# A change to a kernel

A Trainium2 kernel in raw Bass. Each change is traced through the code before it is run; then its result is given, and at the end why.

## The inputs

From the reference program:

~~~python
kernel_name = 'mk_macaron_d1_jaxref_r4_28c420'
~~~

The reference program's inputs, by name, type and shape:

~~~text
L0_attn_x: float32 [1, 4096, 256]
L0_attn_Wk: float32 [256, 256]
L0_attn_Wq: float32 [256, 256]
L0_attn_Wv: float32 [256, 256]
L0_attn_Wo: float32 [256, 256]
L0_attn_bo: float32 [256]
L0_attn_kln_g: float32 [16]
L0_attn_kln_b: float32 [16]
L0_attn_qln_g: float32 [16]
L0_attn_qln_b: float32 [16]
L0_ffn_base_W: float32 [256, 256]
L0_ffn_base_b: float32 [256]
L0_ffn_shared_A: float32 [16, 256]
L0_ffn_shared_B: float32 [256, 16]
L0_ffn_routed_A: float32 [6, 16, 256]
L0_ffn_routed_B: float32 [6, 256, 16]
L0_ffn_router_W: float32 [6, 256]
L0_ffn_router_b: float32 [6]
~~~

## The kernel

This version passes the check below. Parts that the changes do not touch are left out, as marked.

~~~python
import concourse.bass as bass
from concourse import mybir
from contextlib import ExitStack
import math
F32 = mybir.dt.float32
F16 = mybir.dt.float16
BF16 = mybir.dt.bfloat16
I32 = mybir.dt.int32
ALU = mybir.AluOpType
ACTF = mybir.ActivationFunctionType
AX = mybir.AxisListType
T, D = 4096, 256
P = 128
NT = T // P
NH, HS = 16, 16
NE, R = 6, 16
NR = (NE + 1) * R
NA = NR + NE
EPS = 1e-5
CH = 512
NC = T // CH
TC = CH // P
GH = 4
NG = NH // GH
VL = HS + 1
HR = 64
PARTS = (0, 0, 1), (0, 1, 0)
SH = 3 * HS
SHIFT = 256.0
NEG = -1e30
SAFE = 60.0
SCALE = float(D) ** -0.25
SLOTS = 3
RING = 5
XS = 4
ACC, SIDE = 6, 7
START_BANKS = (7, 5, 4, 3)
NW = 7
BLOCKS = (0, 2, 1, 3)
FETCH = 8 * 16
FLAG_STEPS = 7
MAGIC = float(0x5F3759DF)
LOG2E = 1.4426950408889634
LN2 = 0.6931471805599453
def attention_units():
    units, batches = [], []
    for c in range(NC):
        d = TC * c
        for g in range(NG):
            kinds = [([(d, 0, CH, 0)], [slice(0, 8, 4)]), ([(d + 1, P, 3 * P, 0), (d + 3, 3 * P, P, 3 * P)], [slice(0, 8, 4), slice(3, 8, 4)]),
                     (None, [slice(0, 8, 2)])]
            kinds += [([(j, 0, CH, 0)], None) for j in range(d)]
            for i, (rows, masked) in enumerate(kinds):
                first = len(units)
                if rows is None:
                    units.append((c, g, [(GH * g + k, d + 2, 2 * P, 2 * P, k % 2, k // 2 * 2 * P) for k in range(GH)], masked))
                else:
                    for pair in range(GH // 2):
                        units.append((c, g, [(GH * g + 2 * pair + k, j, q0, w, k, col) for j, q0, w, col in rows for k in range(2)], masked))
                batches.append((c, g, list(range(first, len(units))), masked is not None, i == 0, i == len(kinds) - 1))
    return units, batches
UNITS, BATCHES = attention_units()
NU = len(UNITS)
BATCH_OF = {u: b for b, batch in enumerate(BATCHES) for u in batch[2]}
UNIT0 = [min(u for u in range(NU) if UNITS[u][0] == c) for c in range(NC)] + [NU]
GROUP_UNITS = {(c, g): [u for u in range(NU) if UNITS[u][:2] == (c, g)] for c in range(NC) for g in range(NG)}
MASKED = [sum(UNITS[v][3] is not None for v in range(u + 1)) for u in range(NU)]
GROUP_END = {b: NG * batch[0] + batch[1] for b, batch in enumerate(BATCHES) if batch[5]}
LAST_BATCH = {k: b for b, k in GROUP_END.items()}
def front(f, ln, c):
    for k in range(3):
        yield 1.7, f"moments{ln}", (c, k)
    for a in range(2):
        yield 0.8, f"scale{ln}", (c, a)
    for a in range(2):
        yield 1.5, f"turn{ln}", (c, a)
    yield 2, f"inner{f}", c
    for k in range(6):
        yield 1.2, f"route{f}", (c, k)
    yield 1.5, f"weigh{f}", c
    yield 1.5, f"turnin{f}", c
    for a in range(2):
        yield 2.5, f"outer{f}", (c, a)
def prepare(c):
    for k in range(3):
        yield 1.7, "moments1", (c, k)
    for a in range(2):
        yield 0.8, "scale1", (c, a)
    for a in range(2):
        yield 1.5, "turn1", (c, a)
    yield 0, "addbo", c
    if c == 0:
        yield 0, "balance", 0
    tiles = range(TC * c, TC * (c + 1))
    for n in tiles:
        yield 1.8, "qk", n
        if n > tiles[0]:
            yield 0.7, "squares", n - 1
        yield 0.3, "square", n
    yield 1.8, "value", (c, 0)
    yield 0.7, "squares", tiles[-1]
    for k in range(3):
        yield 1.3, "roots", (c, k)
    yield 1.8, "value", (c, 1)
    for n in tiles:
        yield 0.7, "norm", n
    for b in BLOCKS:
        yield 2.5, "heads", (c, b)
def tail(c):
    for stage in ("turnout", "projout"):
        for a in range(2):
            yield 1.5, stage, (c, a)
    yield from front(1, 2, c)
    yield 0, "load", c + XS
def spread(items, first, last):
    items = list(items)
    total = sum(w for w, _, _ in items)
    at, steps = 0.0, {}
    for w, stage, n in items:
        steps.setdefault(first + int(at / total * max(last - first, 1)), []).append((stage, n))
        at += w
    return steps
def startup():
    after = {("scale0", (0, 1)): [("sizes", 0)], ("turn0", (0, 1)): [("weight", 0)], ("route0", (0, 5)): [("weight", 1), ("weight", 2)],
             ("turnin0", 0): [("sizes", 1)], ("outer0", (0, 1)): [("weight", 3), ("weight", 4), ("weight", 5), ("weight", 6)]}
    for _, stage, n in front(0, 0, 0):
        yield stage, n
        yield from after.get((stage, n), [])
def together(*lists):
    steps = [spread(items, 0, 400) for items in lists]
    for k in range(401):
        for s in steps:
            yield from s.get(k, [])
def schedule():
    yield from startup()
    for stage, n in together(prepare(0), front(0, 0, 1)):
        yield stage, n
        if stage == "heads" and n[1] in (2, 3):
            for g in range(2):
                yield "fetch", (0, 2 * (n[1] - 2) + g)
    yield "scores", 0
    yield "scores", 1
    side = {}
    for c in range(NC):
        lists = []
        if c + 1 < NC:
            lists.append(spread(prepare(c + 1), UNIT0[c], max(UNIT0[c + 1] - 12, UNIT0[c] + 6)))
        if c + 2 < NC:
            lists.append(spread(front(0, 0, c + 2), UNIT0[c], UNIT0[c + 1] - 2))
        if c >= 1:
            lists.append(spread(tail(c - 1), UNIT0[c] + 4, UNIT0[c + 1] - 1))
        for u in range(UNIT0[c], UNIT0[c + 1]):
            side[u] = [q for steps in lists for q in steps.get(u, [])]
    values, groups, scored, split = [], [], set(), set()
    fetches = [(c, g) for c in range(1, NC) for g in range(NG)]
    def scores(u):
        yield "scores", u
        c, g = UNITS[u][:2]
        if u == GROUP_UNITS[c, g][-1]:
            scored.add((c, g))
    def fetch_ready():
        while fetches and (fetches[0][0] - 1, fetches[0][1]) in scored and (fetches[0][0], fetches[0][1] // 2) in split:
            yield "fetch", fetches.pop(0)
    for u in range(NU):
        yield "exp", u
        if UNITS[u][3] is not None:
            yield "mask", u
        if u + 2 < NU:
# ... lines 169 to 171 left out
        if BATCHES[b][2][-1] == u:
            values.append((u + (2 if BATCHES[b][3] else 1), b))
        if groups and groups[0][0] <= u:
            yield "divide", groups.pop(0)[1]
        while values and values[0][0] <= u:
            b = values.pop(0)[1]
            yield "values", b
# ... lines 179 to 181 left out
        for stage, n in side[u]:
            yield stage, n
            if stage == "heads" and n[1] >= 2:
                split.add((n[0], n[1] - 2))
                yield from fetch_ready()
# ... lines 187 to 193 left out
    for _, stage, n in tail(NC - 1):
        yield stage, n
ORDER = list(schedule())
def general_order(c):
    if c == 0:
        yield from startup()
    else:
        for _, stage, n in front(0, 0, c):
            yield stage, n
    for _, stage, n in prepare(c):
        yield stage, n
BANK_STAGES = ("sizes", "turn0", "turn1", "turn2", "inner0", "inner1", "turnin0", "turnin1", "outer0", "outer1", "qk", "value", "heads",
               "divide", "turnout", "projout")
SPLIT_STAGES = ("turn0", "turn1", "turn2", "turnin0", "turnin1", "turnout")
def on_scalar(stage, n):
    if stage == "turn0":
        return n[0] <= 3
    if stage == "turnin0":
        return n <= 3
    if stage in ("turn1", "value"):
        return n[0] <= 2
    return stage == "qk" and n // TC <= 2
class Step:
    def __init__(self, sem):
        self.sem, self.n = sem, 0
    def up(self):
        self.n += 1
        return self.sem, 1
    def at(self):
        return self.sem, self.n
class Pass:
    def __init__(self, name, semaphore, order, banks, scalar, x, x_in):
        def s(q):
            return semaphore(f"{name}_{q}")
# ... lines 228 to 236 left out
        self.parts_out = [s(f"parts_out{b}") for b in range(4)]
        self.k_in = [[s(f"k_in{c}_{i}") for i in range(2)] for c in range(NC)]
        self.q_in = [s(f"q_in{g}") for g in range(NG)]
        self.use, self.bank, self.done, self.last, self.scalar, self.high = {}, {}, {}, {}, scalar, {}
        held, count, rotate = {}, {self.read: 0, self.read_act: 0}, True
        for stage, n in order:
# ... lines 243 to 253 left out
def heads(t_):
    return t_.rearrange("p (h c) -> p h c", c=HS)
def build(nc, ap, out, always_general=False):
    ctx = ExitStack()
    with ctx:
        def sb(name, shape, dt=F32):
            return ctx.enter_context(nc.sbuf_tensor(name, shape, dt))
        def semaphore(name):
            return ctx.enter_context(nc.semaphore(name))
        parts_d = nc.dram_tensor("parts_d", [2, 2, NH * HS, T], F16, kind="Internal").ap()
        shift_d = nc.dram_tensor("shift_d", [2, NH, T], F16, kind="Internal").ap()
        gains_d = nc.dram_tensor("gains_d", [4, P], F32, kind="Internal").ap()
        x_all = sb("x", [P, XS, TC, D])
        keys = sb("keys", [P, NH // 2, T], F16)
# ... lines 268 to 282 left out
        hT = [area[q][0:NR + 1, 0:CH].bitcast(F16).rearrange("p (s t) -> p s t", s=2) for q in (0, 2)]
        h4 = [area[q][:, CH:CH + TC * (NR + 1)].rearrange("p (n c) -> p n c", n=TC) for q in (0, 2)]
        qn = area[1][:, :].rearrange("p (n c) -> p n c", n=TC)
        xnT = [sb(f"xnT{i}", [P, 2, 2, CH], F16) for i in range(3)]
        turners = xnT[2][:, :, :, :].rearrange("p s a t -> p (s a t)").bitcast(F32).rearrange("p (k c) -> p k c", c=P)
        ones_sq = turners[:, NW, :]
        centring = area[2][:, 0:P]
        sq = sb("sq", [P, CH])
        qT = (sq, sb("qT", [P, CH]))
        split = sb("split", [P, 2, 4, CH], F16)
        oT = sb("oT", [P, CH])
        att = sb("att", [P, TC, D])
        ones = oT[0:2, 0:CH // 2].bitcast(F16)
        zeros = att[0:2 * NH, :, :].rearrange("p n d -> p (n d)").bitcast(F16)
        ident = sb("ident", [P, P])
# ... lines 298 to 307 left out
        woT = sb("woT", [P, 2, 2, D], F16)
        sums = sb("sums", [P, 8])
        wf = sb("wf", [P, 4])
        wi = sb("wi", [P, 4], I32)
# ... lines 312 to 317 left out
        gains = sb("gains", [P, 4])
        gain_rows = sb("gain_rows", [1, 4, HS])
        absg = sb("absg", [P, 4])
        size = sb("size", [P, 2])
        expo = sb("expo", [P, 2], I32)
        scaled = sb("scaled", [P, 4])
        bound = sb("bound", [1, 16])
        flag = sb("flag", [1, 1], I32)
        st = [sb(f"st{i}", [P, TC, 6]) for i in range(3)]
        mv = [sb(f"mv{i}", [P, TC, 2]) for i in range(3)]
        rstd = [sb(f"rstd{i}", [P, TC]) for i in range(3)]
        var = [sb(f"var{i}", [P, 2, TC]) for i in range(3)]
        lg, ex, fr, fp, rank = ([sb(f"{q}{f}", [P, TC, NE]) for f in range(2)] for q in ("lg", "ex", "fr", "fp", "rank"))
        ip = [sb(f"ip{f}", [P, TC, NE], I32) for f in range(2)]
        wt = [sb(f"wt{f}", [P, TC, NE + 1]) for f in range(2)]
        gt, eq = ([sb(f"{q}{f}", [P, TC, NE, NE], BF16) for f in range(2)] for q in ("gt", "eq"))
        r3 = [sb(f"r3{f}", [P, 4, TC]) for f in range(2)]
        ss = sb("ss", [P, TC, 2 * NH])
        inv = sb("inv", [P, TC, 2 * NH])
        tmp = sb("tmp", [P, TC, 2 * NH])
        den = sb("den", [P, TC, GH])
        ps = ctx.enter_context(nc.psum_tensor("ps", [P, 8 * CH], F32))
        def bank(b, n=1):
            return ps[:, b * CH:(b + n) * CH]
        x_in = [semaphore(f"x_in{c}") for c in range(NC)]
        out_done = [semaphore(f"out_done{c}") for c in range(NC)]
        W_IN = [semaphore(f"w_in{k}") for k in range(NW)]
        W_NEED = [48, 16, 16 * (NE + 3), 16, 16, 16, 16]
        gains_in, rows_in, vec_in, gains_out = (semaphore(q) for q in ("gains_in", "rows_in", "vec_in", "gains_out"))
        sums_zero, sums_ok = semaphore("sums_zero"), semaphore("sums_ok")
        ones_in, shift_in = semaphore("ones_in"), semaphore("shift_in")
        const, zeroed, bnd, bnd_root = (semaphore(q) for q in ("const", "zeroed", "bnd", "bnd_root"))
        gen_in, gen_mm, gen_max, gen_tr, gen_copy, gen_out = (semaphore(q) for q in (
            "gen_in", "gen_mm", "gen_max", "gen_tr", "gen_copy", "gen_out"))
        s_ok, exp_ok, mask_ok, pv, acc_read, bo_ok = (semaphore(q) for q in ("s_ok", "exp_ok", "mask_ok", "pv", "acc_read", "bo_ok"))
        def x_main(c):
            return x_all[:, c % XS, :, :]
        main = Pass("m", semaphore, ORDER, START_BANKS, on_scalar, x_main, lambda c: (x_in[c], 16))
        gen = Pass("g", semaphore, [q for c in range(NC) for q in general_order(c)], (SIDE,), lambda *_: False, lambda c: xg,
                   lambda c: (gen_in, 16 * (c + 1)))
        out_v = out[0].rearrange("(n p) d -> p n d", p=P)
        x_v = ap["x"][0].rearrange("(n p) d -> p n d", p=P)
        NCONST = 20
        gen_parts = {}
        GEN = {n: [(h, k, j0) for h in range(NH) for k, j0 in enumerate(range(0, (n + 1) * P, 4 * CH))] for n in range(NT)}
        GEN_AT = [sum(len(GEN[m]) for m in range(n)) for n in range(NT + 1)]
        block = ctx.enter_context(nc.Block())
        def weigh(e, K, f, c):
            e.wait_ge(K.wt_ok[f], c + 1)
            e.wait_ge(*K.done[f"inner{f}", c])
            e.tensor_copy(h4[f][:, :, NR:NR + 1], power[0][:, 6:7].unsqueeze(1).broadcast_to([P, TC, 1])).then_inc(K.hw_ok[f], 1)
            e.tensor_tensor(h4[f][:, :, 0:NR].rearrange("p n (e r) -> p n e r", r=R), h4[f][:, :, 0:NR].rearrange("p n (e r) -> p n e r", r=R),
                            wt[f][:, :, :].unsqueeze(3).broadcast_to([P, TC, NE + 1, R]), ALU.mult).then_inc(K.hw_ok[f], 1)
        def square(e, K, n):
            if n >= 1:
                e.wait_ge(K.ss_ok, n)
            if n >= TC and n % TC == 0:
                e.wait_ge(K.high_ok, n)
                e.wait_ge(K.low_ok, n)
            e.wait_ge(*K.done["qk", n])
            e.tensor_tensor(sq[:, :], qn[:, n % TC, :], qn[:, n % TC, :], ALU.mult).then_inc(K.sq_ok, 1)
        def low(e, K, c, b):
            k = TC * c + BLOCKS.index(b)
            e.wait_ge(K.high_ok, k + 1)
            e.tensor_tensor(split[:, 1, b, :], qT[k % 2][:, :], split[:, 0, b, :], ALU.subtract).then_inc(K.low_ok, 1)
        def weight_blocks(k):
            if k == 0:
                return [(raw_a[0:NA, ib * P:(ib + 1) * P], NA, P, ib * NA) for ib in range(2)]
            if k == 2:
                return [(raw_b[:, ob, :], P, NR + 1, ob * P) for ob in range(2)]
            return [(wraw[:, k, ob, ib * P:(ib + 1) * P], P, P, ib * D + ob * P) for ib in range(2) for ob in range(2)]
        def weight_target(k, part):
            b = bank(k % 3)
            if k == 0:
                return aT[:, part, :, :], b[:, 0:2 * NA].rearrange("p (a c) -> p a c", a=2)
            if k == 2:
                return bT[0:NR + 1, part, :], b[0:NR + 1, 0:D]
            dst = {1: baseT[:, part, :, :], 3: qkT[:, part, :, 0:D], 4: qkT[:, part, :, D:2 * D], 5: vT[:, part, :, :], 6: woT[:, part, :, :]}[k]
            return dst, b.rearrange("p (a c) -> p a c", a=2)
        def moved(stage, n, b, part=0):
            if stage in ("turn0", "turn1", "turn2", "turnout"):
                c, a = n
                i = {"turn0": 0, "turn1": 1, "turn2": 2, "turnout": 2}[stage]
                return xnT[i][:, part, :, a * D:(a + 1) * D], bank(b).rearrange("p (b t) -> p b t", b=2)
            if stage in ("turnin0", "turnin1"):
                return hT[int(stage[-1])][:, part, :], bank(b)[0:NR + 1, :]
            if stage == "qk":
                return qn[:, n % TC, :], bank(b)
            c, a = n
            n0 = c * TC + 2 * a
            return vf[:, n0:n0 + 2, :, 0:HS], bank(b).rearrange("p (n h c) -> p n h c", n=2, c=HS)
        @block.sync
        def _(sp):
            def load_x(c):
                sp.dma_start(x_main(c), x_v[:, c * TC:(c + 1) * TC, :]).then_inc(x_in[c], 16)
            def write_parts(K, c, b):
                k, t = TC * c + BLOCKS.index(b), slice(c * CH, (c + 1) * CH)
                sp.wait_ge(K.low_ok, k + 1)
                sp.dma_start(parts_d[:, b // 2, b % 2 * P:(b % 2 + 1) * P, t].rearrange("s p t -> p s t"), split[:, :, b, :]).then_inc(K.parts_out[b], 16)
                if b >= 2:
                    sp.wait_ge(K.parts_out[b], 16 * (c + 1))
                    rows = parts_d[:, 1, b % 2 * P:(b % 2 + 1) * P, t].rearrange("s (p e d) t -> s e d p t", p=4, e=2)
                    for e in range(2):
                        for i, s in enumerate(PARTS[1]):
                            sp.dma_start(keys[HR * e + HS * i:HR * e + HS * (i + 1), b % 2 * 4:b % 2 * 4 + 4, t], rows[s, e]).then_inc(K.k_in[c][b % 2], 16)
            def fetch(K, c, g):
                t = slice(c * CH, (c + 1) * CH)
                if K is main and c >= 1:
                    sp.wait_ge(s_ok, GROUP_UNITS[c - 1, g][-1] + 1)
                sp.wait_ge(K.parts_out[g // 2], 16 * (c + 1))
                rows = parts_d[:, 0, g * GH * HS:(g + 1) * GH * HS, t].rearrange("s (p e d) t -> s e d p t", p=2, e=2)
                shifts = shift_d[:, g * GH:(g + 1) * GH, t].rearrange("s (p e) t -> e s p t", e=2)
                for e in range(2):
                    for i, s in enumerate(PARTS[0]):
                        sp.dma_start(queries[HR * e + HS * i:HR * e + HS * (i + 1), 2 * g:2 * g + 2, :], rows[s, e]).then_inc(K.q_in[g], 16)
                    sp.dma_start(queries[HR * e + SH:HR * e + SH + 2, 2 * g:2 * g + 2, :], shifts[e]).then_inc(K.q_in[g], 16)
            half = lambda w: w.rearrange("(b p) e -> p b e", p=P)
            load_x(0)
            sp.dma_start(raw_a[0:R, :], ap["shared_A"]).then_inc(W_IN[0], 16)
            sp.dma_start(raw_a[R:NR, :], ap["routed_A"].rearrange("e r d -> (e r) d")).then_inc(W_IN[0], 16)
            sp.dma_start(raw_a[NR:NA, :], ap["router_W"]).then_inc(W_IN[0], 16)
            sp.dma_start(wraw[:, 1, :, :], half(ap["base_W"])).then_inc(W_IN[1], 16)
            sp.dma_start(rb[:, :], ap["router_b"].partition_broadcast(P)).then_inc(vec_in, 16)
            for k, name in ((3, "Wq"), (4, "Wk"), (5, "Wv"), (6, "Wo")):
                sp.dma_start(wraw[:, k, :, :], half(ap[name])).then_inc(W_IN[k], 16)
            load_x(1)
            for i, name in enumerate(["qln_g", "qln_b", "kln_g", "kln_b"]):
                sp.dma_start(gains_d[i].rearrange("(h n) -> h n", n=HS), ap[name].partition_broadcast(P // HS)).then_inc(gains_out, 16)
            sp.dma_start(bo[:, :], ap["bo"].partition_broadcast(P)).then_inc(vec_in, 16)
            sp.wait_ge(const, NCONST)
            for e in range(2):
                sp.dma_start(keys[HR * e + SH:HR * e + SH + 2, :, :].rearrange("r p (k t) -> r (p k) t", t=CH),
                             ones.unsqueeze(1).broadcast_to([2, NH // 2 * NC, CH])).then_inc(ones_in, 16)
            for i in range(2):
                sp.dma_start(shift_d.rearrange("r h t -> (r h) t")[:, i * T // 2:(i + 1) * T // 2], zeros).then_inc(shift_in, 16)
# ... lines 453 to 456 left out
            load_x(3)
            sp.wait_ge(bnd, FLAG_STEPS)
            value = sp.value_load(flag[0:1, 0:1], min_val=0, max_val=1)
            with sp.If(value == 0):
                sp.wait_ge(shift_in, 32)
                sp.wait_ge(ones_in, 32)
                for c in range(NC):
# ... lines 464 to 471 left out
                    for g in range(NG):
                        fetch(gen, c, g)
                    for n in range(TC * c, TC * (c + 1)):
                        sp.wait_ge(gen_copy, n + 1)
# ... lines 476 to 479 left out
            for stage, n in ORDER:
# ... lines 481 to 485 left out
                elif stage == "heads":
                    write_parts(main, *n)
                elif stage == "fetch":
                    fetch(main, *n)
                elif stage == "load" and n < NC:
                    sp.wait_ge(out_done[n - XS], 32)
                    load_x(n)
# ... lines 493 to 495 left out
        def _(pool):
            def select(o, k, pattern, cm, op, fill):
                pool.memset(o, 0.0).then_inc(const, 1)
                pool.wait_ge(const, 2 * k + 1)
                pool.affine_select(out=o, in_=o, compare_op=op, fill=fill, base=0, pattern=pattern,
                                   channel_multiplier=cm).then_inc(const, 1)
            select(ident[:, :], 0, [[-1, P]], 1, ALU.not_equal, 1.0)
            select(identh[:, :], 1, [[-1, P]], 1, ALU.not_equal, 1.0)
            select(identb[:, :], 2, [[-1, P]], 1, ALU.not_equal, 1.0)
            select(maskN[:, :], 3, [[-1, P]], 1, ALU.is_ge, NEG)
            select(tri[:, :, :], 4, [[-1, NE], [1, NE]], 0, ALU.is_ge, 1.0)
            pool.memset(ones_sq, 1.0).then_inc(const, 1)
            pool.memset(centring, -1.0 / HS).then_inc(const, 1)
            per_head = centring.rearrange("p (h c) -> p h c", c=HS)
            pool.wait_ge(const, 12)
            pool.affine_select(out=per_head, in_=per_head, compare_op=ALU.is_ge, fill=0.0, base=0, pattern=[[-HS, P // HS], [0, HS]],
                               channel_multiplier=1).then_inc(const, 1)
            pool.wait_ge(const, 13)
            pool.affine_select(out=per_head, in_=per_head, compare_op=ALU.is_ge, fill=0.0, base=HS - 1, pattern=[[HS, P // HS], [0, HS]],
                               channel_multiplier=-1).then_inc(const, 1)
            pool.wait_ge(const, 14)
            pool.affine_select(out=centring, in_=centring, compare_op=ALU.not_equal, fill=1.0 - 1.0 / HS, base=0, pattern=[[-1, P]],
                               channel_multiplier=1).then_inc(const, 1)
            for f in range(2):
                pool.memset(wt[f][:, :, 0:1], 1.0).then_inc(const, 1)
            pool.memset(oT[0:2, 0:CH // 2].bitcast(F16), SHIFT).then_inc(const, 1)
            pool.memset(att[:, :, :], 0.0).then_inc(const, 1)
            pool.memset(vf[:, :, :, HS:HS + 1], 1.0).then_inc(const, 1)
            for stage, n in ORDER:
                if stage == "weigh0":
                    weigh(pool, main, 0, n)
                elif stage == "weigh1":
                    weigh(pool, main, 1, n)
                elif stage == "square":
                    square(pool, main, n)
                elif stage == "addbo":
                    pool.wait_ge(vec_in, 32)
                    pool.wait_ge(main.xn_ok[1], 2 * (n + 1))
                    pool.tensor_tensor(x_main(n), x_main(n), bo[:, :].unsqueeze(1).broadcast_to([P, TC, D]), ALU.add).then_inc(bo_ok, 1)
                elif stage == "heads":
                    low(pool, main, *n)
                elif stage == "mask":
                    tiles = probs[:, n % RING, :].rearrange("p (k t) -> p k t", t=P)
                    pool.wait_ge(exp_ok, n + 1)
                    for part in UNITS[n][3]:
                        m = pool.affine_select(out=tiles[:, part, :], in_=tiles[:, part, :], compare_op=ALU.is_ge, fill=0.0, base=0,
                                               pattern=[[0, len(range(8)[part])], [1, P]], channel_multiplier=-1)
                    m.then_inc(mask_ok, 1)
        @block.scalar
        def _(act):
            half = lambda w: w.rearrange("(b p) r -> p b r", p=P)
            for i, name in enumerate(["qln_g", "qln_b", "kln_g", "kln_b"]):
                act.dma_start(gain_rows[:, i, :], ap[name].rearrange("(a n) -> a n", a=1)).then_inc(rows_in, 16)
            act.dma_start(raw_b[:, :, 0:R], half(ap["shared_B"])).then_inc(W_IN[2], 16)
            for e_ in range(NE):
                act.dma_start(raw_b[:, :, R + e_ * R:R + (e_ + 1) * R], half(ap["routed_B"][e_])).then_inc(W_IN[2], 16)
            for b in range(2):
                act.dma_start(raw_b[:, b, NR:NR + 1], ap["base_b"][b * P:(b + 1) * P].rearrange("(a n) -> a n", n=1)).then_inc(W_IN[2], 16)
            act.wait_ge(bnd, 3)
            act.activation(bound[:, 8:12], bound[:, 4:8], ACTF.Sqrt, bias=0.0, scale=1.0).then_inc(bnd_root, 1)
            act.wait_ge(sums_zero, 1)
            for k in range(NW):
                raw = raw_a[0:NA, :] if k == 0 else raw_b if k == 2 else wraw[:, k, :, :]
                rows = NA if k == 0 else P
                col = k if k < 3 else k + 1
                scrap = sq[0:rows, 0:D] if k == 0 else sq[:, 0:2 * (NR + 1)].rearrange("p (a c) -> p a c", a=2) if k == 2 else sq[:, :].rearrange("p (a c) -> p a c", a=2)
                if k >= 1:
                    act.wait_ge(sums_ok, k)
                act.wait_ge(W_IN[k], W_NEED[k])
                act.activation(scrap, raw, ACTF.Square, bias=0.0, scale=1.0, accum_out=sums[0:rows, col:col + 1]).then_inc(sums_ok, 1)
            for stage, n in ORDER:
                if stage == "weight":
                    dst, src = weight_target(n, 0)
                    act.wait_ge(main.w_turned, n + 1)
                    act.activation(dst, src, ACTF.Copy).then_inc(main.w_high, 1)
                elif stage in BANK_STAGES and on_scalar(stage, n):
                    act.wait_ge(main.ready, main.use[stage, n])
                    dst, src = moved(stage, n, main.bank[stage, n])
                    m = act.activation(dst, src, ACTF.Copy)
                    m.then_inc(main.high_act if stage in SPLIT_STAGES else main.read_act, 1)
                elif stage == "exp":
                    u = n
                    if u >= RING:
                        act.wait_ge(pv, BATCH_OF[u - RING] + 1)
                    act.wait_ge(s_ok, u + 1)
                    act.activation(probs[:, u % RING, :], bank(2 * (u % SLOTS), 2), ACTF.Exp, bias=0.0, scale=1.0).then_inc(exp_ok, 1)
        @block.vector
        def _(dve):
            def rsqrt_seed(own, y, v, z):
                dve.wait_ge(*own.at())
                dve.tensor_scalar(z.bitcast(I32), v.bitcast(I32), 1, None, ALU.logical_shift_right).then_inc(*own.up())
                dve.wait_ge(*own.at())
                dve.tensor_scalar(y.bitcast(I32), z.bitcast(I32), -1.0, MAGIC, ALU.mult, ALU.add).then_inc(*own.up())
            def rsqrt_steps(own, y, v, z, count):
                for _ in range(count):
                    dve.wait_ge(*own.at())
                    dve.scalar_tensor_tensor(out=z, in0=y, scalar=-0.5, in1=y, op0=ALU.mult, op1=ALU.mult).then_inc(*own.up())
                    dve.wait_ge(*own.at())
                    dve.tensor_tensor(z, z, v, ALU.mult).then_inc(*own.up())
                    dve.wait_ge(*own.at())
                    dve.scalar_tensor_tensor(out=y, in0=z, scalar=1.5, in1=y, op0=ALU.add, op1=ALU.mult).then_inc(*own.up())
            def moments(K, ln, c, k):
                own, x = K.own, K.x(c)
                if k == 0:
                    if ln == 0:
                        dve.wait_ge(*K.x_in(c))
                    elif ln == 1:
                        dve.wait_ge(*K.done["outer0", (c, 1)])
                    else:
                        dve.wait_ge(*K.done["projout", (c, 1)])
# ... lines 606 to 614 left out
                else:
                    rsqrt_steps(own, rstd[ln][:, :], var[ln][:, 0, :], var[ln][:, 1, :], 3)
            def scale(K, ln, c, a):
                x = K.x(c)
                dve.wait_ge(*K.own.at())
                for i in (2 * a, 2 * a + 1):
                    m = dve.tensor_scalar(xn[ln][:, i, :], x[:, i, :], mv[ln][:, i, 0:1], rstd[ln][:, i:i + 1], ALU.subtract, ALU.mult)
                m.then_inc(K.xn_ok[ln], 1)
            def move(K, stage, n):
                dst, src = moved(stage, n, K.bank[stage, n])
                if stage == "value":
                    dve.wait_ge(const, NCONST)
                dve.wait_ge(K.ready, K.use[stage, n])
                dve.tensor_copy(dst, src).then_inc(K.read, 1)
            def move_parts(K, stage, n):
                high, src = moved(stage, n, K.bank[stage, n])
                low = moved(stage, n, K.bank[stage, n], 1)[0]
                if K.scalar(stage, n):
                    dve.wait_ge(*K.high[stage, n])
                else:
                    dve.wait_ge(K.ready, K.use[stage, n])
                    dve.tensor_copy(high, src).then_inc(*K.own.up())
                    dve.wait_ge(*K.own.at())
                dve.tensor_tensor(low, src, high, ALU.subtract).then_inc(K.read, 1)
            def sizes(K, s):
                own, key = K.own, ("sizes", s)
                dve.wait_ge(K.ready, K.use[key])
# ... lines 642 to 682 left out
            def weight_low(K, k):
                high, src = weight_target(k, 0)
                dve.wait_ge(K.w_high, k + 1)
                dve.tensor_tensor(weight_target(k, 1)[0], src, high, ALU.subtract).then_inc(K.w_ok, 1)
            def inner(K, f, c):
                key = (f"inner{f}", c)
                tiles = bank(K.bank[key])[:, 0:TC * NA].rearrange("p (n c) -> p n c", n=TC)
                dve.wait_ge(vec_in, 32)
                dve.wait_ge(K.ready, K.use[key])
                dve.scalar_tensor_tensor(out=lg[f][:, :, :], in0=tiles[:, :, NR:NA], scalar=power[0][:, 4:5],
                                         in1=rb[:, :].unsqueeze(1).broadcast_to([P, TC, NE]), op0=ALU.mult, op1=ALU.add).then_inc(*K.own.up())
                dve.tensor_scalar(h4[f][:, :, 0:NR], tiles[:, :, 0:NR], power[0][:, 3:4], None, ALU.mult).then_inc(K.read, 1)
            def route(K, f, c, k):
# ... lines 696 to 712 left out
                elif k == 1:
# ... lines 714 to 716 left out
                    dve.tensor_scalar(fp_.bitcast(I32), ip_, 23, None, ALU.logical_shift_left).then_inc(*own.up())
                    dve.tensor_scalar(e_, fr_, coef[9], None, ALU.mult).then_inc(*own.up())
                    for i in range(8, 6, -1):
                        dve.wait_ge(*own.at())
                        dve.scalar_tensor_tensor(out=e_, in0=e_, scalar=coef[i], in1=fr_, op0=ALU.add, op1=ALU.mult).then_inc(*own.up())
                elif k == 2:
                    for i in range(6, 0, -1):
                        dve.wait_ge(*own.at())
                        dve.scalar_tensor_tensor(out=e_, in0=e_, scalar=coef[i], in1=fr_, op0=ALU.add, op1=ALU.mult).then_inc(*own.up())
                elif k == 3:
                    dve.scalar_tensor_tensor(out=e_, in0=e_, scalar=1.0, in1=fp_, op0=ALU.add, op1=ALU.mult).then_inc(*own.up())
                    dve.wait_ge(*own.at())
                    dve.tensor_reduce(r[:, 1, :].unsqueeze(2), e_, AX.X, ALU.add).then_inc(*own.up())
                    dve.tensor_tensor(gt_, other, each, ALU.is_gt).then_inc(*own.up())
                    dve.tensor_tensor(eq_, other, each, ALU.is_equal).then_inc(*own.up())
                elif k == 4:
# ... lines 733 to 738 left out
                    dve.wait_ge(*own.at())
                    dve.scalar_tensor_tensor(out=rank_, in0=rank_, scalar=2.0, in1=e_, op0=ALU.is_lt, op1=ALU.mult).then_inc(*own.up())
                else:
                    dve.tensor_reduce(r[:, 2, :].unsqueeze(2), rank_, AX.X, ALU.add).then_inc(*own.up())
# ... lines 743 to 750 left out
            def outer(K, f, c, a):
                key, x = (f"outer{f}", (c, a)), K.x(c)[:, 2 * a:2 * a + 2, :]
                dve.wait_ge(K.ready, K.use[key])
                dve.scalar_tensor_tensor(out=x, in0=bank(K.bank[key]).rearrange("p (n d) -> p n d", n=2), scalar=power[0][:, 5:6], in1=x,
                                         op0=ALU.mult, op1=ALU.add).then_inc(K.read, 1)
            def sum_squares(K, n):
                dve.wait_ge(K.sq_ok, n + 1)
                dve.tensor_reduce(ss[:, n % TC, :].unsqueeze(2), heads(sq[:, :]), AX.X, ALU.add).then_inc(K.ss_ok, 1)
            def roots(K, c, k):
                v, y, z = (t_[:, :, :].rearrange("p n h -> p (n h)") for t_ in (ss, inv, tmp))
                if k == 0:
                    dve.wait_ge(K.ss_ok, TC * (c + 1))
                    for i in range(2):
                        part = ss[:, :, i * NH:(i + 1) * NH]
                        dve.tensor_scalar(part, part, 1.0 / HS, epsq[:, i:i + 1], ALU.mult, ALU.add).then_inc(*K.own.up())
                    rsqrt_seed(K.own, y, v, z)
                else:
                    rsqrt_steps(K.own, y, v, z, k)
            def norm(K, n):
                q = heads(qn[:, n % TC, :])
                dve.wait_ge(K.sq_ok, n + 1)
                dve.wait_ge(*K.own.at())
                dve.tensor_tensor(q, q, inv[:, n % TC, :].unsqueeze(2).broadcast_to([P, 2 * NH, HS]), ALU.mult).then_inc(K.norm_ok, 1)
            def turn_heads(K, c, b):
                k = TC * c + BLOCKS.index(b)
# ... lines 776 to 783 left out
                if c >= 1:
                    dve.wait_ge(K.parts_out[b], 16 * c)
                dve.wait_ge(*K.done["heads", (c, b)])
                dve.tensor_copy(split[:, 0, b, :], q).then_inc(K.high_ok, 1)
            def front_and_heads(K, stage, n):
                if stage == "balance":
                    balance(K)
                elif stage == "sizes":
                    sizes(K, n)
                elif stage == "weight":
                    weight_low(K, n)
                elif stage in ("moments0", "moments1", "moments2"):
                    moments(K, int(stage[-1]), *n)
                elif stage in ("scale0", "scale1", "scale2"):
                    scale(K, int(stage[-1]), *n)
                elif stage in SPLIT_STAGES:
                    move_parts(K, stage, n)
                elif stage in ("qk", "value"):
                    if not K.scalar(stage, n):
                        move(K, stage, n)
                elif stage in ("inner0", "inner1"):
                    inner(K, int(stage[-1]), n)
                elif stage in ("route0", "route1"):
                    route(K, int(stage[-1]), *n)
                elif stage in ("outer0", "outer1"):
                    outer(K, int(stage[-1]), *n)
                elif stage == "squares":
# ... lines 811 to 817 left out
            def balance(K):
# ... lines 819 to 821 left out
                dve.wait_ge(*own.at())
                dve.scalar_tensor_tensor(out=size[:, :], in0=absg[:, 0::2], scalar=float(HS) ** 0.5, in1=absg[:, 1::2],
                                         op0=ALU.mult, op1=ALU.add).then_inc(*own.up())
                dve.wait_ge(*own.at())
# ... lines 826 to 832 left out
                dve.wait_ge(*own.at())
                dve.tensor_scalar(expo[:, 0:1], size[:, 0:1], 0.5, 127.0, ALU.mult, ALU.add).then_inc(*own.up())
                dve.wait_ge(*own.at())
                dve.tensor_scalar(expo[:, 1:2], expo[:, 0:1], -1.0, 254.0, ALU.mult, ALU.add).then_inc(*own.up())
                dve.wait_ge(*own.at())
                dve.tensor_scalar(size[:, :].bitcast(I32), expo[:, :], 23, None, ALU.logical_shift_left).then_inc(*own.up())
                dve.wait_ge(*own.at())
                for i in range(4):
                    dve.scalar_tensor_tensor(out=scaled[:, i:i + 1], in0=gains[:, i:i + 1], scalar=SCALE, in1=size[:, i // 2:i // 2 + 1],
                                             op0=ALU.mult, op1=ALU.mult).then_inc(*own.up())
                K.balanced = own.at()
            own = Step(bnd)
            dve.memset(sums[:, :], 0.0).then_inc(sums_zero, 1)
            dve.wait_ge(rows_in, 64)
            dve.tensor_reduce(bound[:, 0:4].unsqueeze(2), gain_rows[:, :, :], AX.X, ALU.max, apply_absolute_value=True).then_inc(*own.up())
            dve.wait_ge(*own.at())
            dve.tensor_tensor(gain_rows[:, :, :], gain_rows[:, :, :], gain_rows[:, :, :], ALU.mult).then_inc(*own.up())
            dve.wait_ge(*own.at())
            dve.tensor_reduce(bound[:, 4:8].unsqueeze(2), gain_rows[:, :, :], AX.X, ALU.add).then_inc(*own.up())
            bv = bound[:, :].rearrange("p (k b c) -> p k b c", k=4, c=2)
            dve.wait_ge(bnd_root, 1)
            dve.scalar_tensor_tensor(out=bound[:, 12:14], in0=bv[:, 0, :, 0], scalar=float(HS) ** 0.5, in1=bv[:, 2, :, 1],
                                     op0=ALU.mult, op1=ALU.add).then_inc(*own.up())
            dve.wait_ge(*own.at())
            dve.tensor_tensor(bound[:, 14:15], bound[:, 12:13], bound[:, 13:14], ALU.mult).then_inc(*own.up())
            dve.wait_ge(*own.at())
            dve.tensor_scalar(bound[:, 15:16], bound[:, 14:15], SCALE * SCALE, -1.0 if always_general else SAFE, ALU.mult, ALU.is_le).then_inc(*own.up())
            dve.wait_ge(*own.at())
            dve.tensor_copy(flag[:, :], bound[:, 15:16]).then_inc(*own.up())
            dve.memset(bank(ACC), 0.0).then_inc(zeroed, 1)
            dve.wait_ge(*own.at())
            value = dve.value_load(flag[0:1, 0:1], min_val=0, max_val=1)
            with dve.If(value == 0):
                for c in range(NC):
                    for stage, n in general_order(c):
                        if stage == "weight":
                            dst, src = weight_target(n, 0)
                            dve.wait_ge(gen.w_turned, n + 1)
                            dve.tensor_copy(dst, src).then_inc(gen.w_high, 1)
                        elif stage == "square":
                            square(dve, gen, n)
                        front_and_heads(gen, stage, n)
                        if stage == "weigh0":
                            weigh(dve, gen, 0, n)
                        elif stage == "heads":
                            low(dve, gen, *n)
                    for n in range(TC * c, TC * (c + 1)):
                        dve.wait_ge(*gen.own.at())
                        for i, (h, k, j0) in enumerate(GEN[n]):
                            dve.wait_ge(gen_mm, GEN_AT[n] + i + 1)
                            dve.tensor_reduce(mx2[:, h, k:k + 1], bank(0, 4)[:, 0:min(4 * CH, (n + 1) * P - j0)], AX.X, ALU.max).then_inc(gen_max, 1)
                        dve.wait_ge(gen_max, GEN_AT[n + 1])
                        if len(GEN[n]) == NH:
# ... lines 886 to 904 left out
            for stage, n in ORDER:
# ... lines 906 to 912 left out
                elif stage == "divide":
                    g = n % NG
                    tiles = bank(main.bank["divide", n]).rearrange("p (n q c) -> p n q c", n=TC, q=GH)
                    dve.wait_ge(main.ready, main.use["divide", n])
                    dve.reciprocal(den[:, :, :], tiles[:, :, :, HS]).then_inc(*main.own.up())
                    dve.wait_ge(*main.own.at())
                    dve.tensor_tensor(att[:, :, g * GH * HS:(g + 1) * GH * HS].rearrange("p n (q c) -> p n q c", q=GH), tiles[:, :, :, 0:HS],
                                      den[:, :, :].unsqueeze(3).broadcast_to([P, TC, GH, HS]), ALU.mult).then_inc(main.read, 1)
                elif stage == "projout":
                    c, a = n
# ... lines 923 to 928 left out
        def _(pe):
            def mm(o, lhsT, rhs, start, stop):
                return pe.matmul(o, lhsT, rhs, start=start, stop=stop, skip_group_check=True)
            def side_bank(K, key):
                if K.last[key]:
                    pe.wait_ge(*K.last[key])
                return bank(K.bank[key])
            def mm_parts(o, lhsT, rhs, start, stop):
                mm(o, lhsT(0), rhs(0), start, False)
                mm(o, lhsT(0), rhs(1), False, False)
                return mm(o, lhsT(1), rhs(0), False, stop)
            def sizes(K, s):
                key = ("sizes", s)
                b = side_bank(K, key)
                pe.wait_ge(const, NCONST)
                pe.wait_ge(sums_ok, 3 if s == 0 else NW)
                mm(b[:, 0:4], ones_sq, sums[:, 4 * s:4 * s + 4], True, True).then_inc(K.ready, 1)
            def weight(K, k):
                if k >= 3:
                    pe.wait_ge(K.w_ok, k - 2)
                pe.wait_ge(K.sid_ok, k + 1)
                pe.wait_ge(W_IN[k], W_NEED[k])
                blocks = weight_blocks(k)
                for i, (src, rows, cols, at) in enumerate(blocks):
                    m = mm(bank(k % 3)[0:cols, at:at + rows], src, turners[0:rows, k, 0:rows], i == 0, i == len(blocks) - 1)
                m.then_inc(K.w_turned, 1)
            def turn(K, ln, c, a):
                key = (f"turn{ln}", (c, a))
                b = side_bank(K, key)
                pe.wait_ge(const, NCONST)
                pe.wait_ge(K.xn_ok[ln], 2 * c + a + 1)
                for ib in range(2):
                    for i in range(2):
                        m = pe.transpose(b[:, ib * D + i * P:ib * D + (i + 1) * P], xn[ln][:, 2 * a + i, ib * P:(ib + 1) * P], ident[:, :])
                m.then_inc(K.ready, 1)
            def inner(K, f, c):
                key = (f"inner{f}", c)
                b = side_bank(K, key)
                pe.wait_ge(K.w_ok, 1)
                for a in range(2):
                    pe.wait_ge(*K.done[f"turn{2 * f}", (c, a)])
                for i in range(TC):
                    for ib in range(2):
                        m = mm_parts(b[:, i * NA:(i + 1) * NA], lambda s: xnT[2 * f][:, s, ib, i * P:(i + 1) * P], lambda s: aT[:, s, ib, :],
                                     i == 0 and ib == 0, i == TC - 1 and ib == 1)
                m.then_inc(K.ready, 1)
            def turn_inner(K, f, c):
                key = (f"turnin{f}", c)
                b = side_bank(K, key)
                pe.wait_ge(K.hw_ok[f], 2 * (c + 1))
                for i in range(TC):
                    m = pe.transpose(b[0:NR + 1, i * P:(i + 1) * P], h4[f][:, i, :], ident[:, :])
                m.then_inc(K.ready, 1)
            def outer(K, f, c, a):
                key = (f"outer{f}", (c, a))
                b = side_bank(K, key)
                pe.wait_ge(K.w_ok, 3)
                pe.wait_ge(*K.done[f"turnin{f}", c])
                for i in range(2):
                    t = slice((2 * a + i) * P, (2 * a + i + 1) * P)
                    o = b[:, i * D:(i + 1) * D]
                    for ib in range(2):
                        mm_parts(o, lambda s: xnT[2 * f][:, s, ib, t], lambda s: baseT[:, s, ib, :], i == 0 and ib == 0, False)
                    m = mm_parts(o, lambda s: hT[f][:, s, t], lambda s: bT[:, s, :], False, i == 1)
                m.then_inc(K.ready, 1)
            def project(K, n):
                c, t = n // TC, slice(n % TC * P, (n % TC + 1) * P)
                b = side_bank(K, ("qk", n))
                pe.wait_ge(K.w_ok, 5)
                for i in range(2):
                    pe.wait_ge(*K.done["turn1", (c, i)])
                for ib in range(2):
                    m = mm_parts(b, lambda s: xnT[1][:, s, ib, t], lambda s: qkT[:, s, ib, :], ib == 0, ib == 1)
                m.then_inc(K.ready, 1)
            def value(K, c, a):
                b = side_bank(K, ("value", (c, a)))
                pe.wait_ge(K.w_ok, 6)
                for i in range(2):
                    pe.wait_ge(*K.done["turn1", (c, i)])
                for i in range(2):
                    for ib in range(2):
                        m = mm_parts(b[:, i * D:(i + 1) * D], lambda s: xnT[1][:, s, ib, (2 * a + i) * P:(2 * a + i + 1) * P],
                                     lambda s: vT[:, s, ib, :], i == 0 and ib == 0, i == 1 and ib == 1)
                m.then_inc(K.ready, 1)
            def turn_heads(K, c, b):
                o = side_bank(K, ("heads", (c, b)))
                pe.wait_ge(K.norm_ok, TC * (c + 1))
                for i in range(TC):
                    m = pe.transpose(o[:, i * P:(i + 1) * P], qn[:, i, b * P:(b + 1) * P], ident[:, :])
                m.then_inc(K.ready, 1)
            def front_and_heads(K, stage, n):
# ... lines 1020 to 1037 left out
                elif stage == "heads":
                    turn_heads(K, *n)
            pe.wait_ge(bnd, FLAG_STEPS)
            flag_value = pe.value_load(flag[0:1, 0:1], min_val=0, max_val=1)
            with pe.If(flag_value == 0):
                for c in range(NC):
                    for stage, n in general_order(c):
                        front_and_heads(gen, stage, n)
                    for n in range(TC * c, TC * (c + 1)):
                        pe.wait_ge(gen.w_ok, NW)
                        pe.wait_ge(ones_in, 32)
                        for i in range(2):
                            pe.wait_ge(gen.k_in[c][i], 6 * 16)
                        for g in range(NG):
                            pe.wait_ge(gen.q_in[g], FETCH * (c + 1))
# ... lines 1053 to 1071 left out
            def scores(u):
# ... lines 1073 to 1080 left out
                if u == GROUP_UNITS[c, g][0]:
                    pe.wait_ge(main.q_in[g], FETCH * (c + 1))
                    if g % 2 == 0:
                        pe.wait_ge(main.k_in[c][g // 2], 6 * 16)
                for h, j, q0, w, b, col in blocks:
                    half = slice(HR * (h % 2), HR * (h % 2) + SH + 2)
# ... lines 1087 to 1145 left out
INPUTS = {
# ... lines 1147 to 1151 left out
def kernel(**inputs):
# ... lines 1153 to 1157 left out
    for name, short in INPUTS.items():
        a = np.ascontiguousarray(inputs[name])
        arrays[f"in_{short}"] = a
        aps[short] = nc.dram_tensor(f"in_{short}", a.shape, mybir.dt.from_np(a.dtype), kind="ExternalInput").ap()
    shape = tuple(inputs["L0_attn_x"].shape)
    out = nc.dram_tensor("out_x", shape, F32, kind="ExternalOutput").ap()
# ... lines 1164 to 1167 left out
~~~

## The check

Each version is built for the chip and then run in the instruction-level simulator with its race detector on. The run must end, and the outputs must be finite and agree with the reference within bounds. A version can fail by a data race, a semaphore race, a deadlock, NaN or inf, wrong values, a read of memory that it has not written, or a refusal by the build. The simulator fills memory that was never written with NaN and refuses most reads of bytes that still belong to an earlier tile.

## Change 1, to the kernel above

~~~diff
--- before.py
+++ after.py
@@ -90,6 +90,8 @@
         yield 1.5, "turn1", (c, a)
     yield 0, "addbo", c
     if c == 0:
+        yield 0, "weight", 5
+        yield 0, "weight", 6
         yield 0, "balance", 0
     tiles = range(TC * c, TC * (c + 1))
     for n in tiles:
@@ -122,18 +124,18 @@
     return steps
 def startup():
     after = {("scale0", (0, 1)): [("sizes", 0)], ("turn0", (0, 1)): [("weight", 0)], ("route0", (0, 5)): [("weight", 1), ("weight", 2)],
-             ("turnin0", 0): [("sizes", 1)], ("outer0", (0, 1)): [("weight", 3), ("weight", 4), ("weight", 5), ("weight", 6)]}
+             ("weigh0", 0): [("sizes", 1)], ("turnin0", 0): [("weight", 3), ("weight", 4)]}
     for _, stage, n in front(0, 0, 0):
         yield stage, n
         yield from after.get((stage, n), [])
 def together(*lists):
-    steps = [spread(items, 0, 400) for items in lists]
+    steps = [spread(items, first, last) for items, first, last in lists]
     for k in range(401):
         for s in steps:
             yield from s.get(k, [])
 def schedule():
     yield from startup()
-    for stage, n in together(prepare(0), front(0, 0, 1)):
+    for stage, n in together((prepare(0), 0, 280), (front(0, 0, 1), 30, 400)):
         yield stage, n
         if stage == "heads" and n[1] in (2, 3):
             for g in range(2):
@@ -344,7 +346,7 @@
         W_IN = [semaphore(f"w_in{k}") for k in range(NW)]
         W_NEED = [48, 16, 16 * (NE + 3), 16, 16, 16, 16]
         gains_in, rows_in, vec_in, gains_out = (semaphore(q) for q in ("gains_in", "rows_in", "vec_in", "gains_out"))
-        sums_zero, sums_ok = semaphore("sums_zero"), semaphore("sums_ok")
+        sums_zero, sums_ok, warm = semaphore("sums_zero"), semaphore("sums_ok"), semaphore("warm")
         ones_in, shift_in = semaphore("ones_in"), semaphore("shift_in")
         const, zeroed, bnd, bnd_root = (semaphore(q) for q in ("const", "zeroed", "bnd", "bnd_root"))
         gen_in, gen_mm, gen_max, gen_tr, gen_copy, gen_out = (semaphore(q) for q in (
@@ -406,6 +408,13 @@
             c, a = n
             n0 = c * TC + 2 * a
             return vf[:, n0:n0 + 2, :, 0:HS], bank(b).rearrange("p (n h c) -> p n h c", n=2, c=HS)
+        def read_keys(e_, K, c, b):
+            t = slice(c * CH, (c + 1) * CH)
+            e_.wait_ge(K.parts_out[b], 16 * (c + 1))
+            rows = parts_d[:, 1, b % 2 * P:(b % 2 + 1) * P, t].rearrange("s (p e d) t -> s e d p t", p=4, e=2)
+            for e in range(2):
+                for i, s in enumerate(PARTS[1]):
+                    e_.dma_start(keys[HR * e + HS * i:HR * e + HS * (i + 1), b % 2 * 4:b % 2 * 4 + 4, t], rows[s, e]).then_inc(K.k_in[c][b % 2], 16)
         @block.sync
         def _(sp):
             def load_x(c):
@@ -414,12 +423,8 @@
                 k, t = TC * c + BLOCKS.index(b), slice(c * CH, (c + 1) * CH)
                 sp.wait_ge(K.low_ok, k + 1)
                 sp.dma_start(parts_d[:, b // 2, b % 2 * P:(b % 2 + 1) * P, t].rearrange("s p t -> p s t"), split[:, :, b, :]).then_inc(K.parts_out[b], 16)
-                if b >= 2:
-                    sp.wait_ge(K.parts_out[b], 16 * (c + 1))
-                    rows = parts_d[:, 1, b % 2 * P:(b % 2 + 1) * P, t].rearrange("s (p e d) t -> s e d p t", p=4, e=2)
-                    for e in range(2):
-                        for i, s in enumerate(PARTS[1]):
-                            sp.dma_start(keys[HR * e + HS * i:HR * e + HS * (i + 1), b % 2 * 4:b % 2 * 4 + 4, t], rows[s, e]).then_inc(K.k_in[c][b % 2], 16)
+                if b >= 2 and not (K is main and c == 0):
+                    read_keys(sp, K, c, b)
             def fetch(K, c, g):
                 t = slice(c * CH, (c + 1) * CH)
                 if K is main and c >= 1:
@@ -546,13 +551,15 @@
             half = lambda w: w.rearrange("(b p) r -> p b r", p=P)
             for i, name in enumerate(["qln_g", "qln_b", "kln_g", "kln_b"]):
                 act.dma_start(gain_rows[:, i, :], ap[name].rearrange("(a n) -> a n", a=1)).then_inc(rows_in, 16)
+            act.wait_ge(sums_zero, 1)
+            act.activation(bound[:, 12:13], sums[0:1, 0:1], ACTF.Sqrt, bias=0.0, scale=1.0).then_inc(warm, 1)
             act.dma_start(raw_b[:, :, 0:R], half(ap["shared_B"])).then_inc(W_IN[2], 16)
+            act.wait_ge(bnd, 3)
+            act.activation(bound[:, 8:12], bound[:, 4:8], ACTF.Sqrt, bias=0.0, scale=1.0).then_inc(bnd_root, 1)
             for e_ in range(NE):
                 act.dma_start(raw_b[:, :, R + e_ * R:R + (e_ + 1) * R], half(ap["routed_B"][e_])).then_inc(W_IN[2], 16)
             for b in range(2):
                 act.dma_start(raw_b[:, b, NR:NR + 1], ap["base_b"][b * P:(b + 1) * P].rearrange("(a n) -> a n", n=1)).then_inc(W_IN[2], 16)
-            act.wait_ge(bnd, 3)
-            act.activation(bound[:, 8:12], bound[:, 4:8], ACTF.Sqrt, bias=0.0, scale=1.0).then_inc(bnd_root, 1)
             act.wait_ge(sums_zero, 1)
             for k in range(NW):
                 raw = raw_a[0:NA, :] if k == 0 else raw_b if k == 2 else wraw[:, k, :, :]
@@ -573,6 +580,8 @@
                     dst, src = moved(stage, n, main.bank[stage, n])
                     m = act.activation(dst, src, ACTF.Copy)
                     m.then_inc(main.high_act if stage in SPLIT_STAGES else main.read_act, 1)
+                elif stage == "fetch" and n[0] == 0 and n[1] % 2 == 0:
+                    read_keys(act, main, 0, 2 + n[1] // 2)
                 elif stage == "exp":
                     u = n
                     if u >= RING:
@@ -851,6 +860,7 @@
             dve.tensor_reduce(bound[:, 4:8].unsqueeze(2), gain_rows[:, :, :], AX.X, ALU.add).then_inc(*own.up())
             bv = bound[:, :].rearrange("p (k b c) -> p k b c", k=4, c=2)
             dve.wait_ge(bnd_root, 1)
+            dve.wait_ge(warm, 1)
             dve.scalar_tensor_tensor(out=bound[:, 12:14], in0=bv[:, 0, :, 0], scalar=float(HS) ** 0.5, in1=bv[:, 2, :, 1],
                                      op0=ALU.mult, op1=ALU.add).then_inc(*own.up())
             dve.wait_ge(*own.at())
~~~

### Trace

**1. The diff, hunk by hunk.**
- `prepare(0)` yields `weight 5` and `weight 6` between `addbo` and `balance`: banks 2 and 0, `wraw`, `turners`, `vT`, `woT`, `w_turned/w_high/w_ok`.
- `startup`: `sizes 1` moves behind `weigh0`, and `weight 3, 4` behind `turnin0`.
- `together` takes a first and last per list: `prepare(0)` over 0..280, `front(0,0,1)` over 30..400.
- A new semaphore `warm`.
- `read_keys(e_, K, c, b)` is factored out. SP skips it for main with c=0.
- ACT gains a Sqrt from `sums[0:1,0:1]` into `bound[:,12:13]`. The `bnd_root` Sqrt moves ahead of most `raw_b` DMAs.
- ACT runs `read_keys` at `fetch (0,0)` and `(0,2)`.
- DVE waits `warm` before it writes `bound[:,12:14]`.

**2. Are all seven weights still made once, in order?** `front` yields `("weigh0", 0)` and `("turnin0", 0)`, so both keys match. The sequence is 0; 1,2; sizes 1; 3,4; then 5,6 from `prepare(0)`. `general_order(0)` is `startup()` plus `prepare(0)`, so it also gets 0..6. Positional waits such as `w_turned, n+1` and `w_ok, k-2` keep their numbers. Bank reuse: weight 3 (bank 0) waits `w_ok` 1; weight 5 (bank 2) waits 3, so weight 2 was read; weight 6 (bank 0) waits 4, so weight 3 was read. DVE reads each bank only after `w_high`, which ACT raises on completion, so the two do not collide. Start stages rotate over 7, 5, 4, 3, disjoint from 0..2.

**3. Do consumers get their weights?** `project` waits `w_ok` 5 (weights 0..4) and `value` waits 6 (0..5). In `ORDER`, weights 5 and 6 precede `qk 0`, so PE has already issued them. `outer0` needs `w_ok` 3, made before it. Weight 3 waits `sid_ok` 4, from `sizes 1`, which precedes it on PE and DVE. No cycle appears: PE's `sizes 1` waits `sums_ok` 7, raised by ACT's loop ahead of its `ORDER` loop, and that loop waits only DMAs and itself.

**4. Can `sizes 1` on DVE now run beside `weigh0` on the Pool engine?** Formerly PE reached `sizes 1` only after `turnin0`'s `hw_ok` wait; now it may overlap. `weigh` reads `power[0][:, 6:7]`, `h4[0]` and `wt[0]`. The body of `sizes` is left out. The quantities in `power[0]` columns 3..6 scale A, B and the base, whose sums are columns 0..2 of `sums`, the `s=0` set. The index in `power[0]` points to a separate entry per set. The printed lines show no overlapping write, though a hidden one remains a risk.

**5. What is written between the old and new place of weights 5 and 6?** The prepare weights total about 41, and `addbo` falls at 9.7, so step 65 of 280. By then `front(0,0,1)` has reached about 2.6 of 26.9: its first two `moments`. Besides these come `outer0`, `moments1`, `scale1` (`xn[1]`), `turn1` (`xnT[1]`) and `addbo`. `turners` lies in `xnT[2]`, first overwritten by `turnout` in the tail of chunk 0, after PE has used it. Where `wraw` lies is left out. `qn`, `split`, the parts rows of `keys`, queries and probabilities are written only by stages after weight 6 in `ORDER`, each dependent on later PE work.

**6. `sq` as scrap.** ACT squares weights into `sq`, and the Pool engine's `square 0` writes it. `square 0` waits on `qk 0`, which needs `w_ok` 5, hence `sizes 1`, hence `sums_ok` 7. The chain closes this.

**7. Interleaving of chunk 1's front with chunk 0's preparation.** `turn0 (1,0)` on ACT overwrites `xnT[0]`, read by PE in `outer0 (0,*)`. ACT waits for `ready` of `turn0 (1,0)`, issued on PE after `outer0 (0,1)`; the Trainium skill (TensorE) says matmuls complete in program order. `h4[0]` is rewritten by `inner0 1`, whose `ready` follows `turnin0 0` likewise. Every bucket index is at most 400, inside `range(401)`.

**8. `read_keys` on ACT.** `heads (0,2)` is followed by `fetch (0,0),(0,1)`, and `heads (0,3)` by `(0,2),(0,3)`. ACT issues `b = 2 + 0//2 = 2` and `b = 2 + 2//2 = 3`. Each makes 2 × 3 DMAs, 96 on `k_in[0][0]` or `[1]`, and PE waits `6 * 16` = 96. For c ≥ 1, and for gen, SP still issues them. Nothing is issued twice.
Can the wait be met by mixed increments? It needs `parts_out[2] >= 16`. SP's next write to that semaphore needs `low_ok` for chunk 1, after DVE's `wait_ge(K.parts_out[b], 16 * c)`, so the first sixteen have all landed. This is a full count, as the Trainium skill (DMA) requires.
The DRAM columns read are chunk 0's; chunk 1 writes others. In `keys`, rows 48, 49, 112 and 113 belong to `ones`; the parts fill 0..47 and 64..111. ACT inherits SP's earlier ordering because the DMA that raises `parts_out` was issued by SP.

**9. Can ACT block here for ever?** It needs `heads (0,2)` through DVE, Pool and SP. All ACT work those need stands earlier in `ORDER`. SP's `fetch (0,0)` waits `parts_out[0]`, block 0, written first. The last one, `heads (0,3)`, behaves alike. No cycle.

**10. The early Sqrt.** `sums_zero` is raised by DVE's first memset, so the input is a written 0 and Sqrt gives 0. The output `bound[:,12:13]` is overwritten by DVE only after `warm`, and that later write precedes its readers. DVE's other accesses before that are columns 0..8, and ACT's second Sqrt uses 4..11, so they are disjoint. `FLAG_STEPS` stays 7, since `warm` is not `bnd`.
ACT's later `accum_out` writes `sums[...,0]`, which the warm Sqrt read, with no semaphore between them on ACT. This is a write after a read, with another activation between; the Trainium skill (PSUM page) calls ScalarE's queue strict FIFO, and its measured staleness concerns reads after writes. The older read cannot see the later accumulator value, since that value comes from an activation two places behind it.

**11. The `bnd_root` move.** ACT waits `bnd` 3 before six pairs of `raw_b` loads. DVE reaches 3 from `rows_in` 64 alone, whose four DMAs are already issued. `W_IN[2]` still gets 1 + 6 + 2 = 9 increments of 16, equal to `16 * (NE + 3)`. No cycle.

**12. Weighing.** The riskiest new access is ACT's write of `keys` for chunk 0, closed by `e_.wait_ge(K.parts_out[b], 16 * (c + 1))` before it and the `k_in` wait of 96 after it. What remains are unseen aliases of `wraw` and the body of `sizes`, and the same-engine overwrite of `sums`. None is shown to fail, so the forecast is a pass.

Verdict before the run: it passes the check (chance of passing: 80 in 100).

### Result

The version failed with a data race.

~~~text
RaceCondition: Single-core race (core 0)
WRITE(sums) without proper synchronization with prior op READ(sums) which is Activation instruction #5, but this WRITE is only synchronized with Activation instructions through #0.
Prior Instruction I-1900 : ACT Activation wait:S[sums_zero]>=1 out=[dt.float32@bound_set+12:[[16, 1], [1, 1]]] in=[dt.float32@sums_set:[[8, 1], [1, 1]], 0, 1, 0] func=ActivationFunctionType.Sqrt  update:S[warm]++1
Current Instruction I-1914 : ACT Activation wait:S[w_in0]>=48 out=[dt.float32@sq_set:[[512, 118], [1, 256]], dt.float32@sums_set:[[8, 118], [1, 1]]] in=[dt.float32@ring_set:[[5120, 118], [1, 256]], 0, 1, 0] func=ActivationFunctionType.Square  update:S[sums_ok]++1
~~~

## Trying a fix

Step 10 noticed this pair but wrongly excused it by queue order. In the message, prior I-1900, Activation instruction #5, is the added Sqrt: it reads `sums[0:1, 0:1]` and raises `warm`. Current I-1914 is the weight loop's Square for `k == 0`, which writes column 0 of `sums` on 118 partitions through `accum_out`. Row 0, column 0 belongs to both. Before I-1914 ACT waits for `bnd` 3 and `sums_zero`, which the DVE raises before it waits `warm`, and `W_IN[0]`, which DMAs raise; the `sums_ok` wait starts at `k >= 1`. Thus its own engine is known only through #0. The added Sqrt set this off. ACT must wait for that Sqrt's completion before the loop; `warm` already signals it, and a wait there orders all seven accumulator writes. `bound` column 12 is already guarded by the DVE's `warm` wait.

~~~diff
--- before.py
+++ after.py
@@ -562,4 +562,5 @@
                 act.dma_start(raw_b[:, b, NR:NR + 1], ap["base_b"][b * P:(b + 1) * P].rearrange("(a n) -> a n", n=1)).then_inc(W_IN[2], 16)
             act.wait_ge(sums_zero, 1)
+            act.wait_ge(warm, 1)
             for k in range(NW):
                 raw = raw_a[0:NA, :] if k == 0 else raw_b if k == 2 else wraw[:, k, :, :]
~~~

`warm` reaches 1 only when the Sqrt completes, so the first Square is ordered after its read. The Sqrt stands earlier on ACT and waits only for the DVE's first memset, so no cycle arises; `warm` has one increment and both waits ask for 1. The remaining risk is a second fault hidden until now: an alias of `wraw` with an early stage, or the keys read moved to ACT. The printed waits cover the latter, so a pass is likelier. Chance of passing: 80 in 100.

The patched version passed the check.

The run confirms that the wait on `warm` closes the reported race and that nothing else fails the check; the version was not run on a chip. The patch cures the fault and keeps the whole change. It gives up only overlap between that Sqrt and the first Square. The second `sums_zero` wait has been redundant since change 1, because ACT makes the same wait before the Sqrt. Alternatively, the Sqrt could read column 3 of `sums`, which no `accum_out` writes (not run).

## Why change 1 failed

By the messages and the passing run, the detector wants a same-engine write after a read on ACT ordered, here by a completion wait; ACT's issue order does not count. ACT's `bnd` 3 wait, which stands between the two accesses, does not help, as DVE reaches 3 before it waits `warm`. Before the change `sums_zero` covered the only earlier access, the memset. A wrong result on a chip is not to be expected (not run): the Sqrt's value is discarded.

The trace in hindsight. The forecast of a pass for change 1 was wrong. Step 10 found the exact pair, "with no semaphore between them on ACT", and then closed it on the strict FIFO queue and the activation in between. It assumed without checking that the detector accepts queue order for a write after a read. The Trainium skill's FIFO statement concerns the queue and gives no completion signal; it supports, at most, an argument that a chip is unharmed. The check, however, includes the race detector. Printed code pointed the other way: between its own Squares ACT runs `act.wait_ge(sums_ok, k)`, although they share the scrap `sq` on one engine in program order. The first Square had no such wait behind the new Sqrt until the patched version.

Step 12 then named the `keys` write as the riskiest access, when the open pair was `sums`. Step 11's "six pairs of `raw_b` loads" is also a miscount: after the moved wait come six `routed_B` loads and two `base_b` loads, eight in all.

Two smaller slips changed nothing. Step 5 lists `outer0` between the old and new place of weights 5 and 6, but the old place was after `outer0 (0,1)`, so only weights 3 and 4 crossed it. Step 10 gives DVE's earlier columns of `bound` as 0..8, but the slices `0:4` and `4:8` cover 0..7.

To carry over. When a change adds an instruction that reads a buffer which a later instruction on the same engine overwrites, look for an explicit drain of that engine between the two, or for a wait that can pass only once the new reader has completed, since this race detector does not take ScalarE's queue order for it. It may be on the semaphore that the reader raises, or on one that another engine raises after its own wait for the reader.
